# A change to a kernel

A Trainium2 kernel in raw Bass. Each change is traced through the code before it is run; then its result is given, and at the end why.

## The kernel

This version passes the check below. Parts that the changes do not touch are left out, as marked.

~~~python
from contextlib import ExitStack
import concourse.bass as bass
from concourse import mybir
ALU = mybir.AluOpType
ACT = mybir.ActivationFunctionType
AX = mybir.AxisListType
F32 = mybir.dt.float32
BF16 = mybir.dt.bfloat16
U32 = mybir.dt.uint32
P = 128
HEADS = 16
QUADS = 4
PAIRS = 2
PARTS = 3
SLOTS = PARTS * PARTS
CHUNK = 512
# ... lines 17 to 24 stand in the diff
class Signal:
    def __init__(self, sem, per, by=1):
        self.sem, self.per, self.by = sem, per, by
    def at(self, b, k):
        return (b * self.per + k + 1) * self.by
def build(nc, x, w_dq, w_uq, w_dkv, w_uk, w_uv, w_o, w_gate, w_up, w_down, out):
    B, T, C = x.shape
    LAT = w_dkv.shape[0]
    FF = w_gate.shape[0]
    HS = C // HEADS
    NT = T // P
    NC = T // CHUNK
    PER = CHUNK // P
    FT = (FF + P - 1) // P
    FTAIL = FF - (FT - 1) * P
    FB = FF // BLOCK
    CB = C // BLOCK
# ... lines 42 to 64 stand in the diff
    with ExitStack() as ctx:
        def sb(name, shape, dt=F32):
            return ctx.enter_context(nc.sbuf_tensor(name, shape, dt))
        def ps(name, shape, dt=F32):
            return ctx.enter_context(nc.psum_tensor(name, shape, dt))
        def sig(name, per=1, by=1):
            return Signal(ctx.enter_context(nc.semaphore(name)), per, by)
        ring = [ps(f"ring{i}", [P, 2, CHUNK]) for i in range(3)]
# ... lines 73 to 76 left out
        ident16 = sb("ident16", [P, P], BF16)
        mask_q = sb("mask_q", [P, P], BF16)
        mask_k = sb("mask_k", [P, P], BF16)
# ... lines 80 to 96 left out
        probs = sb("probs", [P, P_RING, 2, CHUNK])
# ... lines 98 to 108 left out
        parts3 = [sb(f"part{n}", [P, 2, T], BF16) for n in range(PARTS)]
        rest = sb("rest", [P, 2, CHUNK])
        q_op = sb("q_op", [P, HEADS, T], BF16)
        k_op = sb("k_op", [P, HEADS, T], BF16)
        v_stage = sb("v_stage", [P, NT, HEADS, HS])
        v_op = sb("v_op", [P, NT, HEADS, 32])
        MX = 2 * PAIRS * NT
        top = sb("top", [P, NC, PAIRS, 2, NT])
# ... lines 117 to 125 left out
        mv = sb("mv", [P, NT, 2])
        rstd = sb("rstd", [P, NT])
        x1 = sb("x1", [P, NT, C])
# ... lines 129 to 143 left out
        h_wide = sb("h_wide", [P, 2, FB])
        h_inv = sb("h_inv", [P, 2, FB])
        h_t = sb("h_t", [P, NT, FT, P])
        z = sb("z", [P, 2, PER, C])
# ... lines 148 to 154 stand in the diff
        ones_in = sig("ones_in")
        prep_mm = sig("prep_mm")
        prep_cp = sig("prep_cp")
        wq_v = sig("wq_v")
        wq_p = sig("wq_p")
        scale_p = sig("scale_p")
        zeroed = sig("zeroed")
        xp_in = sig("xp_in", 1, 16)
# ... lines 163 to 181 stand in the diff
        g_mm, g_exp, g_cp, u_mm, gu_v = [sig(f"g_{n}", NT) for n in ("mm", "exp", "cp", "up", "gu")]
        d_p, s_v, h_p = [sig(f"h_{n}", NT) for n in ("one", "sig", "h")]
# ... lines 184 to 190 stand in the diff
                 "gate": g_cp, "up": gu_v, "ht": ht_cp, "down": z_v}
        block = ctx.enter_context(nc.Block())
        def tile_pos(b, a, s):
            u = a + s // STEPS
            return b + u // QUADS, u % QUADS, s % STEPS
        @block.sync
        def _(sp):
            for dst, src in ((s_dq, w_dq), (s_uq, w_uq), (s_dkv, w_dkv), (s_uk, w_uk), (s_uv, w_uv), (s_o, w_o)):
                sp.dma_start(dst[:, :], src).then_inc(wt_in.sem, 16)
            sp.dma_start(xp[:, :, :], x[0].rearrange("(n p) c -> p n c", p=P)).then_inc(xp_in.sem, 16)
            sp.dma_start(r[:, :, :], x[0].rearrange("(n p) c -> p n c", p=P)).then_inc(r_in.sem, 16)
            sp.wait_ge(zeroed.sem, 7)
            sp.dma_start(k_op[ROWS:ROWS + PARTS, :, :],
# ... lines 204 to 220 stand in the diff
                    sp.dma_start(q_op[ROWS + s:ROWS + s + 1, 4 * a:4 * (a + 1), :].rearrange("o h (n q) -> o (h n) q", q=P),
                                 top_t[MX * s:MX * (s + 1), :]).then_inc(mrow_in.sem, 16)
            for n in range(2):
                scratch_out(0, n)
            for a in range(QUADS):
                operands_in(0, a)
            max_rows_in(0, 0)
            for b in range(B):
                if b > 0:
                    operands_in(b, QUADS - 1)
                if b + 1 < B:
# ... lines 232 to 260 stand in the diff
                sp.wait_ge(stored[c].sem, stored[c].at(B - 1, 0))
        @block.tensor
        def _(pe):
            pe.wait_ge(wt_in.sem, 6 * 16)
            pe.wait_ge(consts.sem, 4)
            nc.tensor.transpose(misc[0:LAT, 0:C], s_uq[:, :], ident[:, :])
            nc.tensor.transpose(misc[:, C:2 * C], s_o[:, :], ident[:, :]).then_inc(prep_mm.sem, 1)
# ... lines 268 to 270 left out
            nc.tensor.matmul(misc[0:LAT, 2 * C:3 * C], s_uv[:, :], o_t[:, :], start=True, stop=True).then_inc(prep_mm.sem, 1)
            pe.wait_ge(prep_cp.sem, 2)
            nc.tensor.matmul(misc[0:LAT, 0:C], s_uk[:, :], aq_t[:, :], start=True, stop=True)
            nc.tensor.matmul(misc[:, C:2 * C], s_dkv[:, :], ve[:, :], start=True, stop=True).then_inc(prep_mm.sem, 1)
            pe.wait_ge(prep_cp.sem, 3)
            nc.tensor.matmul(misc[:, 0:C], s_dkv[:, :], ke_t[:, :], start=True, stop=True).then_inc(prep_mm.sem, 1)
            pe.wait_ge(prep_cp.sem, 4)
            prev = [None]
            def misc_job(kind, b, k):
# ... lines 280 to 282 left out
                if kind == "xt":
                    if k == 0:
                        pe.wait_ge(xp_in.sem, xp_in.at(b, 0))
                    for n in range(PER):
                        last = nc.tensor.transpose(misc[:, n * P:(n + 1) * P], xp[:, PER * k + n, :], ident[:, :])
                    last.then_inc(xt_mm.sem, 1)
# ... lines 289 to 293 left out
                elif kind == "v":
                    for n in range(PER):
                        last = nc.tensor.matmul(misc[:, n * P:(n + 1) * P], x_t[:, (PER * k + n) * P:(PER * k + n + 1) * P],
                                                bv[:, :], start=True, stop=True)
                    last.then_inc(v_mm.sem, 1)
                elif kind == "mt":
                    pe.wait_ge(m_3.sem, m_3.at(b, k))
                    nc.tensor.transpose(misc16[0:PARTS * MX, 0:P], top_parts[:, :, :].rearrange("q s m -> q (s m)"),
                                        ident16[:, :]).then_inc(mt_mm.sem, 1)
                elif kind == "yn":
                    pe.wait_ge(yt_cp.sem, yt_cp.at(b, k))
                    for n in range(PER):
                        last = nc.tensor.transpose(misc[:, n * P:(n + 1) * P], yt[:, k % 2, n * P:(n + 1) * P], ident[:, :])
                    last.then_inc(yn_mm.sem, 1)
                elif kind == "x1t":
                    pe.wait_ge(xq_p.sem, xq_p.at(b, 0))
                    for n in range(PER):
                        t = PER * k + n
                        last = nc.tensor.transpose(misc[:, n * P:(n + 1) * P],
                                                   xq[:, CB * t:CB * (t + 1), :].rearrange("p n k -> p (n k)"), ident[:, :])
                    last.then_inc(x1t_mm.sem, 1)
                elif kind in ("gate", "up"):
                    pe.wait_ge(x1t_cp.sem, x1t_cp.at(b, k // PER))
                    w, s = (wg_t, g_mm) if kind == "gate" else (wu_t, u_mm)
                    nc.tensor.matmul(misc[:, 0:FF], xq_t[:, k * P:(k + 1) * P], w[:, :], start=True, stop=True).then_inc(s.sem, 1)
                elif kind == "ht":
                    pe.wait_ge(hq_p.sem, hq_p.at(b, k))
                    hf = hx[:, k % 2, :, :].rearrange("p n k -> p (n k)")
                    for f in range(FT):
                        w = min(P, FF - f * P)
                        last = nc.tensor.transpose(misc[0:w, f * P:(f + 1) * P], hf[:, f * P:f * P + w], ident[:, :])
                    last.then_inc(ht_mm.sem, 1)
                elif kind == "down":
                    pe.wait_ge(ht_cp.sem, ht_cp.at(b, PER * (k + 1) - 1))
                    for n in range(PER):
                        for f in range(FT):
                            w = min(P, FF - f * P)
                            last = nc.tensor.matmul(misc[:, n * P:(n + 1) * P], h_t[0:w, PER * k + n, f, :], wd_t[0:w, f, :],
                                                    start=(f == 0), stop=(f == FT - 1))
                    last.then_inc(dn_mm.sem, 1)
# ... lines 334 to 382 stand in the diff
            for s in range(STEPS + LEAD):
                if s >= 3:
                    pe.wait_ge(s_max.sem, s - 2)
                score_max(0, s // STEPS, s % STEPS, s % 3)
                if s == STEPS - 1:
                    misc_job("mt", 0, 0)
# ... lines 389 to 404 left out
            for b in range(B + 1):
                for n in range(BODY):
                    if b < B:
                        a, s = n // STEPS, n % STEPS
                        nb, na, ns = tile_pos(b, a, s + STEPS + LEAD)
                        if nb < B:
                            if n < 2 and b == 0:
                                pe.wait_ge(s_max.sem, STEPS + LEAD)
                            else:
                                pn = b * BODY + n - 2
                                pe.wait_ge(t_exp.sem, pn + 1)
                            score_max(nb, na, ns, 2 * n % 3)
                        if nb < B:
                            pe.wait_ge(s_max.sem, b * BODY + n + STEPS + LEAD)
                        else:
# ... lines 420 to 430 stand in the diff
        @block.scalar
        def _(act):
            act.wait_ge(wq_p.sem, 1)
            for n, w in ((0, w_gate), (1, w_up)):
                whole = (FT - 1) * P
                dst = wn[:, CB * FT * n:CB * FT * (n + 1), :].rearrange("p (f n) k -> p f (n k)", f=FT)
                act.dma_start(dst[:, 0:FT - 1, :], w[0:whole].rearrange("(f p) c -> p f c", p=P)).then_inc(ffw_in.sem, 16)
                act.dma_start(dst[0:FTAIL, FT - 1, :], w[whole:FF]).then_inc(ffw_in.sem, 16)
            act.dma_start(wn[:, 2 * FT * CB:, :].rearrange("p n k -> p (n k)"), w_down).then_inc(ffw_in.sem, 16)
            def copies(*pairs):
                for dst, src in pairs:
                    last = nc.scalar.copy(dst, src)
                last.then_inc(prep_cp.sem, 1)
# ... lines 444 to 450 left out
            copies((bk[:, :], misc[:, 0:C]))
            def misc_read(kind, b, k):
                if kind == "xt":
                    act.wait_ge(xt_mm.sem, xt_mm.at(b, k))
                    if b > 0:
                        act.wait_ge(v_mm.sem, v_mm.at(b - 1, 1))
                    nc.scalar.copy(x_t[:, k * CHUNK:(k + 1) * CHUNK], misc[:, :]).then_inc(xt_cp.sem, 1)
                elif kind in "qk":
# ... lines 459 to 465 stand in the diff
                    if b > 0:
                        act.wait_ge(vop_p.sem, vop_p.at(b - 1, QUADS - 1))
                    nc.scalar.copy(v_stage[:, PER * k:PER * (k + 1), :, :].rearrange("p n h d -> p (n h d)"),
                                   misc[:, :]).then_inc(v_cp.sem, 1)
                elif kind == "mt":
                    act.wait_ge(mt_mm.sem, mt_mm.at(b, k))
                    if (b, k) != (0, 0):
                        act.wait_ge(mrow_in.sem, mrow_in.at(b, PARTS * k) - 16)
                    nc.scalar.copy(top_t[:, :], misc16[0:PARTS * MX, 0:P]).then_inc(mt_cp.sem, 1)
                elif kind == "x1t":
                    act.wait_ge(x1t_mm.sem, x1t_mm.at(b, k))
                    if b > 0:
                        act.wait_ge(u_mm.sem, u_mm.at(b - 1, NT - 1))
                    nc.scalar.copy(xq_t[:, k * CHUNK:(k + 1) * CHUNK], misc[:, :]).then_inc(x1t_cp.sem, 1)
# ... lines 480 to 486 left out
                elif kind == "ht":
                    act.wait_ge(ht_mm.sem, ht_mm.at(b, k))
                    if b > 0:
                        act.wait_ge(dn_mm.sem, dn_mm.at(b - 1, k // PER))
# ... lines 491 to 507 stand in the diff
            for kind, k in (("xt", 0), ("xt", 1), ("q", 0), ("q", 1), ("k", 0), ("k", 1), ("v", 0), ("v", 1), ("mt", 0)):
                misc_read(kind, 0, k)
            for n in range(2 * FT):
                f = n % FT
                w = min(P, FF - f * P)
                dst = wg_t if n < FT else wu_t
                act.wait_ge(prep_mm.sem, 5 + n)
                copies((dst[:, f * P:f * P + w], misc[:, 0:w]))
# ... lines 516 to 518 left out
                copies((wd_t[0:w, f, :], misc[0:w, 0:P]))
            for b in range(B + 1):
                for n in range(BODY):
# ... lines 522 to 528 stand in the diff
                            out_copy(b, NC * a - 1)
                        elif a == 0 and b > 0:
                            out_copy(b - 1, QUADS * NC - 1)
                    for kind, d, k in at_step[n]:
                        if 0 <= b + d < B and (b < B or d < 0):
                            misc_read(kind, b + d, k)
        @block.vector
        def _(dve):
            nc.vector.memset(top[:, :, :, :, :], MASKED)
            dve.wait_ge(ffw_in.sem, 5 * 16)
            dve.wait_ge(wq_p.sem, 1)
            nc.vector.tensor_reduce(w_amax[:, :], wn[:, :, :], AX.X, ALU.max, apply_absolute_value=True).then_inc(wq_v.sem, 1)
            def part_rest(b, n):
                dve.wait_ge(p1_cp.sem, p1_cp.at(b, n))
                if b * 4 + n >= 2:
                    dve.wait_ge(p3_p.sem, p3_p.at(b, n) - 2)
# ... lines 545 to 557 stand in the diff
                    dve.wait_ge(m_r2.sem, b * QUADS + a)
                nc.vector.tensor_tensor(top_all[:, :], top[:, 0, :, :, :].rearrange("q p e n -> q (p e n)"),
                                        top[:, 1, :, :, :].rearrange("q p e n -> q (p e n)"), ALU.max).then_inc(m_all.sem, 1)
            for n in range(4):
                part_rest(0, n)
            for s in range(STEPS + LEAD):
                maximum(0, s // STEPS, s % STEPS, s % 3)
# ... lines 565 to 572 left out
            nc.vector.tensor_scalar(w_b[:, :, :], w_b[:, :, :], 1.0, ROUND, ALU.max, ALU.mult).then_inc(wq_v.sem, 1)
            def output(b, k):
# ... lines 575 to 577 left out
                nc.vector.reciprocal(inv[:, :, :], y4[:, :, :, HS]).then_inc(yn_inv.sem, 1)
# ... lines 579 to 581 left out
                nc.vector.tensor_tensor(yq[:, :, :, :], y4[:, :, :, 0:HS],
                                        inv[:, :, :].unsqueeze(3).to_broadcast([P, PER, 4, HS]), ALU.mult).then_inc(yn_mul.sem, 1)
                dve.wait_ge(yn_mul.sem, yn_mul.at(b, k))
                dve.wait_ge(r_in.sem, r_in.at(b, 0))
                rr = r[:, PER * c:PER * (c + 1), 4 * HS * a:4 * HS * (a + 1)]
                nc.vector.tensor_tensor(rr, rr, yq[:, :, :, :].rearrange("p n h d -> p n (h d)"), ALU.add).then_inc(yn_add.sem, 1)
            def norm_stats(b):
                dve.wait_ge(yn_add.sem, yn_add.at(b, QUADS * NC - 1))
                for t in range(NT):
                    last = nc.vector.bn_stats(stats[:, t, :], r[:, t, :])
# ... lines 592 to 604 stand in the diff
                                            ALU.max, apply_absolute_value=True).then_inc(xa_v.sem, 1)
                elif stage == 1:
                    dve.wait_ge(xw_p.sem, xw_p.at(b, 0))
                    if b > 0:
                        dve.wait_ge(xd_p.sem, xd_p.at(b - 1, 0))
                    nc.vector.reciprocal(x_inv[:, :], x_wide[:, :]).then_inc(xi_v.sem, 1)
                else:
                    dve.wait_ge(xd_p.sem, xd_p.at(b, 0))
                    if b > 0:
                        dve.wait_ge(xr_p.sem, xr_p.at(b - 1, 0))
                    nc.vector.tensor_scalar(xc[:, :, :].bitcast(U32), xq[:, :, :].bitcast(U32), 0x7F800000, None,
                                            ALU.bitwise_and).then_inc(xe_v.sem, 1)
                    dve.wait_ge(xe_v.sem, xe_v.at(b, 0))
                    nc.vector.tensor_scalar(xc[:, :, :], xc[:, :, :], 1.0, ROUND, ALU.max, ALU.mult).then_inc(xc_v.sem, 1)
            def up_product(b, t):
# ... lines 620 to 623 left out
                nc.vector.tensor_tensor(gu[:, t % 2, :], misc[:, 0:FF], gs[:, t % 2, :], ALU.mult).then_inc(gu_v.sem, 1)
            def quant_h(b, t, stage):
# ... lines 626 to 641 left out
                elif stage == 3:
# ... lines 643 to 648 left out
                    nc.vector.tensor_scalar(hc[:, n, :, :], hc[:, n, :, :], 1.0, ROUND, ALU.max, ALU.mult).then_inc(hc_v.sem, 1)
            def second_norm(b, c):
                dve.wait_ge(dn_mm.sem, dn_mm.at(b, c))
                if b > 0:
                    dve.wait_ge(stored[c].sem, stored[c].at(b - 1, 0))
                nc.vector.tensor_tensor(z[:, c, :, :], misc[:, :].rearrange("p (n c) -> p n c", n=PER),
                                        x1[:, PER * c:PER * (c + 1), :], ALU.add).then_inc(z_v.sem, 1)
                dve.wait_ge(z_v.sem, z_v.at(b, c))
                for t in range(PER):
                    last = nc.vector.bn_stats(stats2[:, t, :], z[:, c, t, :])
# ... lines 659 to 665 stand in the diff
            for b in range(B + 1):
                for n in range(BODY):
                    a, s = n // STEPS, n % STEPS
                    if b < B:
                        nb, na, ns = tile_pos(b, a, s + STEPS + LEAD)
                        if nb < B:
# ... lines 672 to 674 left out
                    for kind, d, k in at_step[n]:
                        if 0 <= b + d < B and (b < B or d < 0):
                            if kind in ("q", "k"):
                                part_rest(b + d, k + (2 if kind == "k" else 0))
                            elif kind == "yn":
                                output(b + d, k)
                            elif kind == "up":
                                up_product(b + d, k)
                            elif kind == "down":
                                second_norm(b + d, k)
# ... lines 685 to 696 stand in the diff
            for dst, value in ((ident[:, :], 0.0), (mask_q[:, :], 0.0), (mask_k[:, :], 0.0),
                               (v_op[:, :, :, HS + 1:32], 0.0), (v_op[:, :, :, HS:HS + 1], 1.0),
                               (neg_half[:, :], -0.5), (ones_row[:, :], 1.0)):
                nc.gpsimd.memset(dst, value).then_inc(zeroed.sem, 1)
# ... lines 701 to 709 left out
            select(mask_q[:, :], [[-1, P]], ALU.is_ge, MASKED)
            select(mask_k[:, :], [[1, P]], ALU.is_ge, MASKED, sign=-1)
            pool.wait_ge(consts.sem, 3)
            nc.gpsimd.tensor_copy(ident16[:, :], ident[:, :]).then_inc(consts.sem, 1)
# ... lines 714 to 720 stand in the diff
                nc.gpsimd.tensor_tensor(p3, rest[:, n % 2, :], p2, ALU.subtract).then_inc(p3_p.sem, 1)
            def values(b, a):
                pool.wait_ge(v_cp.sem, v_cp.at(b, 1))
                if b > 0:
                    pool.wait_ge(av_mm.sem, av_mm.at(b - 1, STEPS // 2 * (a + 1) - 1))
                nc.gpsimd.tensor_copy(v_op[:, :, 4 * a:4 * (a + 1), 0:HS], v_stage[:, :, 4 * a:4 * (a + 1), :]).then_inc(vop_p.sem, 1)
            def top_split(b, a):
                v, t = top_all[:, :], top_rest[:, :]
                ps_ = [top_parts[:, s, :] for s in range(PARTS)]
                pool.wait_ge(m_all.sem, m_all.at(b, a))
                if b * QUADS + a > 0:
                    pool.wait_ge(mt_mm.sem, b * QUADS + a)
                nc.gpsimd.tensor_scalar(ps_[0], v, -1.0, None, ALU.mult).then_inc(m_1.sem, 1)
# ... lines 734 to 736 left out
                nc.gpsimd.tensor_scalar(ps_[1], t, -1.0, None, ALU.mult).then_inc(m_2.sem, 1)
# ... lines 738 to 740 left out
                nc.gpsimd.tensor_scalar(ps_[2], t, -1.0, None, ALU.mult).then_inc(m_3.sem, 1)
# ... lines 742 to 747 left out
            nc.gpsimd.tensor_scalar(w_scale[:, :], w_amax[:, :], 1.0 / 6.0, 1e-12, ALU.mult, ALU.max).then_inc(scale_p.sem, 1)
            pool.wait_ge(scale_p.sem, 1)
            nc.gpsimd.tensor_scalar(w_wide[:, :], w_scale[:, :], DOWN, None, ALU.mult).then_inc(wq_p.sem, 1)
            pool.wait_ge(wq_v.sem, 2)
            nc.gpsimd.tensor_tensor(w_a[:, :, :], wn[:, :, :], w_inv[:, :].unsqueeze(2).to_broadcast([P, WB, BLOCK]),
                                    ALU.mult).then_inc(wq_p.sem, 1)
# ... lines 754 to 756 left out
            nc.gpsimd.tensor_tensor(w_a[:, :, :], w_a[:, :, :], w_b[:, :, :], ALU.subtract).then_inc(scale_p.sem, 1)
            pool.wait_ge(scale_p.sem, 3)
            nc.gpsimd.tensor_tensor(w_a[:, :, :], w_a[:, :, :], w_scale[:, :].unsqueeze(2).to_broadcast([P, WB, BLOCK]),
                                    ALU.mult).then_inc(wq_p.sem, 1)
            def rstd_of(dst, var, n, ve, rs, b, k):
# ... lines 762 to 777 stand in the diff
                pool.wait_ge(s1.sem, s1.at(b, k))
                nc.gpsimd.tensor_scalar(wide, sc_, DOWN, None, ALU.mult).then_inc(s2.sem, 1)
            def rounded(dst, magic, sc_, ready, s1, s2, s3, b, k):
                pool.wait_ge(ready.sem, ready.at(b, k))
                nc.gpsimd.tensor_tensor(dst, dst, magic, ALU.add).then_inc(s1.sem, 1)
                pool.wait_ge(s1.sem, s1.at(b, k))
                nc.gpsimd.tensor_tensor(dst, dst, magic, ALU.subtract).then_inc(s2.sem, 1)
                pool.wait_ge(s2.sem, s2.at(b, k))
                nc.gpsimd.tensor_tensor(dst, dst, sc_, ALU.mult).then_inc(s3.sem, 1)
            def quant_x(b, stage):
                sh = [P, NT * CB, BLOCK]
                if stage == 0:
                    if b > 0:
                        pool.wait_ge(xi_v.sem, xi_v.at(b - 1, 0))
                    scales(x_amax[:, :], x_sc[:, :], x_wide[:, :], xa_v, xs_p, xw_p, b, 0)
                elif stage == 1:
                    pool.wait_ge(xi_v.sem, xi_v.at(b, 0))
                    if b > 0:
                        pool.wait_ge(x1t_mm.sem, x1t_mm.at(b - 1, 1))
                    nc.gpsimd.tensor_tensor(xq[:, :, :], x1[:, :, :].rearrange("p n (m k) -> p (n m) k", k=BLOCK),
                                            x_inv[:, :].unsqueeze(2).to_broadcast(sh), ALU.mult).then_inc(xd_p.sem, 1)
                else:
                    rounded(xq[:, :, :], xc[:, :, :], x_sc[:, :].unsqueeze(2).to_broadcast(sh), xc_v, xu_p, xr_p, xq_p, b, 0)
            def ffn(b, t, stage):
# ... lines 802 to 806 left out
                elif stage == 1:
                    pool.wait_ge(s_v.sem, s_v.at(b, t))
                    pool.wait_ge(gu_v.sem, gu_v.at(b, t))
                    nc.gpsimd.tensor_tensor(hn.rearrange("p n k -> p (n k)"), gu[:, n, :], eg[:, n, :], ALU.mult).then_inc(h_p.sem, 1)
# ... lines 811 to 814 left out
                elif stage == 3:
                    pool.wait_ge(hi_v.sem, hi_v.at(b, t))
                    if g >= 2:
                        pool.wait_ge(ht_mm.sem, g - 1)
# ... lines 819 to 831 stand in the diff
                    if s == 3:
                        if a == 0 and 0 < b < B:
                            values(b, QUADS - 1)
                        elif a > 0 and b + 1 < B:
                            values(b + 1, a - 1)
                    for kind, d, k in at_step[n]:
# ... lines 838 to 855 stand in the diff
        'L0_ffn_w_gate', 'L0_ffn_w_up', 'L0_ffn_w_down']
def kernel(**inputs):
    import numpy as _np
# ... lines 859 to 863 left out
    for name in _INS:
        a = _np.ascontiguousarray(inputs[name])
        arrays[f"in_{name}_dram"] = a
        args.append(nc.dram_tensor(f"in_{name}_dram", a.shape, _mybir.dt.from_np(a.dtype), kind="ExternalInput").ap())
    shape = arrays["in_L0_attn_x_dram"].shape
    args.append(nc.dram_tensor("out_0_dram", shape, _mybir.dt.float32, kind="ExternalOutput").ap())
# ... lines 870 to 872 left out
~~~

## The check

Each version is built for the chip and then run in the instruction-level simulator with its race detector on. The run must end, and the outputs must be finite and agree with the reference within bounds. A version can fail by a data race, a semaphore race, a deadlock, NaN or inf, wrong values, a read of memory that it has not written, or a refusal by the build. The simulator fills memory that was never written with NaN and refuses most reads of bytes that still belong to an earlier tile. The race detector takes semaphore waits and drains, with what follows from them, as order. Queue order serves between TensorE's matmuls and transposes, except in the row-tile case below; on another engine it does not order a compute instruction's write after an earlier compute instruction's read, whatever the distance. It also counts as data races, when nothing orders them, two engines on one PSUM bank and 32-partition quadrant, reads included; two matmuls from different row tiles of one tiling mode into one bank and quadrant; and two Pool instructions in which different Q7 cores both read or both write the same 16 partitions, the cores being counted from each operand's start partition. A wait on an engine's compute instruction covers its earlier compute instructions. Most reads of SBUF or PSUM bytes last written under another tensor's name are refused, padding included.

## Change 1, to the kernel above

~~~diff
--- before.py
+++ after.py
@@ -17,8 +17,8 @@
 BLOCK = 16
 EPS = 1e-5
 MASKED = -1e30
-LEAD = 9
-STEPS = 24
+LEAD = 6
+STEPS = 18
 P_RING = 6
 ROUND = 1.5 * 2.0 ** 22
 DOWN = 1.0 + 2.0 ** -22
@@ -42,23 +42,38 @@
     ROWS = SLOTS * HS
     SCALE = float(HS) ** -0.5
     BODY = QUADS * STEPS
-    S_LIST = [(i, kc, p) for i in range(NT) for kc in range(i // PER + 1) for p in range(PAIRS)]
-    T_LIST = [(c, j, p) for c in range(NC) for j in range(PER * (c + 1)) for p in range(PAIRS)]
-    Q_PART = [s // PARTS for s in range(SLOTS)]
-    K_PART = [s % PARTS for s in range(SLOTS)]
+    S_LIST = [[(i, kc, p, at, n) for i, kc, at, n in tile] for p in range(PAIRS) for tile in (
+        [(3, 0, 0, 4 * P)], [(0, 0, 0, P), (2, 0, P, 3 * P)], [(1, 0, 0, 2 * P), (5, 1, 2 * P, 2 * P)],
+        [(4, 0, 0, 4 * P)], [(5, 0, 0, 4 * P)], [(6, 0, 0, 4 * P)], [(7, 0, 0, 4 * P)],
+        [(4, 1, 0, P), (6, 1, P, 3 * P)], [(7, 1, 0, 4 * P)])]
+    T_LIST = []
+    for c in range(NC):
+        first = PER * c
+        T_LIST += [[(c, j, p, 0, 4 * P)] for j in range(first + 1) for p in range(PAIRS)]
+        T_LIST += [[(c, first + 1, p, 0, 3 * P), (c, first + 3, p, 3 * P, P)] for p in range(PAIRS)]
+        T_LIST += [[(c, first + 2, p, 2 * P * p, 2 * P) for p in range(PAIRS)]]
+    W_LIST = []
+    for c in range(NC):
+        for j in [*range(PER * c + 2), PER * c + 3, PER * c + 2]:
+            where = {p: (t, at) for t, tile in enumerate(T_LIST) for cc, jj, p, at, n in tile if (cc, jj) == (c, j)}
+            W_LIST.append((max(t for t, _ in where.values()), c, j, where))
+    W_LIST.sort(key=lambda w: w[0])
+    WS = len(W_LIST)
+    FREED = [max(n + 1 for n, w in enumerate(W_LIST) if t in [x for x, _ in w[3].values()]) for t in range(STEPS)]
+    LAST_W = [max(n for n, w in enumerate(W_LIST) if w[1] == c) for c in range(NC)]
     assert len(S_LIST) == STEPS and len(T_LIST) == STEPS
-    jobs = [(4, "yn", -1, QUADS * NC - 1)]
+    jobs = [(3, "yn", -1, QUADS * NC - 1)]
     for a in range(QUADS):
-        jobs.append((STEPS * a + 13, "yn", 0, NC * a))
+        jobs.append((STEPS * a + 9, "yn", 0, NC * a))
         if a < QUADS - 1:
-            jobs.append((STEPS * a + 28, "yn", 0, NC * a + 1))
-    jobs += [(STEPS * a + 17, "mt", (a + 1) // QUADS, (a + 1) % QUADS) for a in range(QUADS)]
-    jobs += [(6, "xt", 1, 0), (7, "xt", 1, 1), (9, "q", 1, 0), (10, "q", 1, 1), (11, "k", 1, 0),
-             (12, "k", 1, 1), (15, "v", 1, 0), (16, "v", 1, 1)]
-    jobs += [(19, "x1t", -1, 0), (20, "x1t", -1, 1)]
+            jobs.append((STEPS * a + 21, "yn", 0, NC * a + 1))
+    jobs += [(STEPS * a + 14, "mt", (a + 1) // QUADS, (a + 1) % QUADS) for a in range(QUADS)]
+    jobs += [(2, "xt", 1, 0), (4, "xt", 1, 1), (5, "q", 1, 0), (7, "q", 1, 1), (8, "k", 1, 0),
+             (10, "k", 1, 1), (11, "v", 1, 0), (12, "v", 1, 1)]
+    jobs += [(13, "x1t", -1, 0), (14, "x1t", -1, 1)]
     for t in range(NT):
-        jobs += [(21 + 8 * t, "gate", -1, t), (22 + 8 * t, "up", -1, t), (32 + 8 * t, "ht", -1, t)]
-    jobs += [(61, "down", -1, 0), (92, "down", -1, 1)]
+        jobs += [(15 + 6 * t, "gate", -1, t), (16 + 6 * t, "up", -1, t), (24 + 6 * t, "ht", -1, t)]
+    jobs += [(45, "down", -1, 0), (69, "down", -1, 1)]
     order = {k: n for n, k in enumerate(["yn", "mt", "xt", "q", "k", "v", "x1t", "down", "ht", "up", "gate"])}
     jobs.sort(key=lambda j: (j[0], order[j[1]]))
     at_step = [[(kind, d, k) for s, kind, d, k in jobs if s == n] for n in range(BODY)]
@@ -148,7 +163,7 @@
         stats2 = sb("stats2", [P, PER, 6])
         mv2 = sb("mv2", [P, PER, 2])
         rstd2 = sb("rstd2", [P, PER])
-        scratch = {w: nc.dram_tensor(f"scratch_{w}", [B, C, SLOTS, T], BF16, kind="Internal").ap() for w in "qk"}
+        scratch = {w: nc.dram_tensor(f"scratch_{w}", [B, C, PARTS, T], BF16, kind="Internal").ap() for w in "qk"}
         wt_in = sig("wt_in")
         ffw_in = sig("ffw_in")
         consts = sig("consts")
@@ -163,19 +178,19 @@
         r_in = sig("r_in", 1, 16)
         xt_mm, xt_cp = sig("xt_mm", 2), sig("xt_cp", 2)
         qk_mm, p1_cp, r1_v, p2_p, p3_p = sig("qk_mm", 4), sig("p1_cp", 4), sig("r1_v", 4), sig("p2_p", 4), sig("p3_p", 4)
-        scr = [sig(f"scr_{n}", SLOTS, 16) for n in "qk"]
-        op_in = [sig(f"op_in{a}", 2, 16) for a in range(QUADS)]
+        scr = [sig(f"scr_{n}", PARTS, 16) for n in "qk"]
+        op_in = [sig(f"op_in{a}", PARTS + SLOTS, 16) for a in range(QUADS)]
         v_mm, v_cp, vop_p = sig("v_mm", 2), sig("v_cp", 2), sig("vop_p", QUADS)
         s_mm, s_max = sig("s_mm", BODY), sig("s_max", BODY)
         m_all, m_1, m_r1, m_2, m_r2, m_3 = [sig(f"m_{n}", QUADS) for n in ("all", "1", "r1", "2", "r2", "3")]
         mt_mm, mt_cp = sig("mt_mm", QUADS), sig("mt_cp", QUADS)
         mrow_in = sig("mrow_in", QUADS * PARTS, 16)
         t_mm, t_exp = sig("t_mm", BODY), sig("t_exp", BODY)
-        av_mm = sig("av_mm", BODY // 2)
+        av_mm = sig("av_mm", QUADS * WS)
         yt_cp = sig("yt_cp", QUADS * NC)
         yn_mm, yn_inv, yn_mul, yn_add = [sig(f"yn_{n}", QUADS * NC) for n in ("mm", "inv", "mul", "add")]
         ln_st, ln_mv, ln_ve, ln_rs = sig("ln_st", 1), sig("ln_mv", 1), sig("ln_ve", 1), sig("ln_rs", 1)
-        x1_p = sig("x1_p", 1)
+        x1_v = sig("x1_v", 1)
         xa_v, xs_p, xw_p, xi_v, xd_p, xe_v, xc_v, xu_p, xr_p, xq_p = [
             sig(f"x_{n}", 1) for n in ("amax", "scale", "wide", "inv", "div", "exp", "magic", "up", "round", "quant")]
         x1t_mm, x1t_cp = sig("x1t_mm", 2), sig("x1t_cp", 2)
@@ -184,7 +199,7 @@
         ha_v, hs_p, hw_p, hi_v, hd_p, he_v, hc_v, hu_p, hr_p, hq_p = [
             sig(f"hq_{n}", NT) for n in ("amax", "scale", "wide", "inv", "div", "exp", "magic", "up", "round", "quant")]
         ht_mm, ht_cp = sig("ht_mm", NT), sig("ht_cp", NT)
-        dn_mm, z_v, z_st, z_mv, z_ve, z_rs, fin_p = [
+        dn_mm, z_v, z_st, z_mv, z_ve, z_rs, fin_v = [
             sig(f"dn_{n}", 2) for n in ("mm", "z", "stats", "mv", "ve", "rstd", "fin")]
         stored = [sig(f"stored{c}", 1, 16) for c in range(2)]
         frees = {"yn": yn_mul, "mt": mt_cp, "xt": xt_cp, "q": r1_v, "k": r1_v, "v": v_cp, "x1t": x1t_cp,
@@ -204,17 +219,22 @@
                          ones_row[:, :].unsqueeze(1).to_broadcast([PARTS, HEADS, T])).then_inc(ones_in.sem, 16)
             def scratch_out(b, n):
                 sp.wait_ge(p3_p.sem, p3_p.at(b, 2 * n + 1))
-                for slot, part in enumerate((Q_PART, K_PART)[n]):
-                    sp.dma_start(scratch["qk"[n]][b, :, slot], parts3[part][:, n, :]).then_inc(scr[n].sem, 16)
+                for part in range(PARTS):
+                    sp.dma_start(scratch["qk"[n]][b, :, part], parts3[part][:, n, :]).then_inc(scr[n].sem, 16)
             def operands_in(b, a):
                 if a == 0:
                     for s in scr:
-                        sp.wait_ge(s.sem, s.at(b, SLOTS - 1))
+                        sp.wait_ge(s.sem, s.at(b, PARTS - 1))
                 if b > 0:
                     sp.wait_ge(t_mm.sem, t_mm.at(b - 1, STEPS * (a + 1) - 1))
-                for which, dst in (("q", q_op), ("k", k_op)):
-                    sp.dma_start(dst[0:ROWS, 4 * a:4 * (a + 1), :],
-                                 scratch[which][b, 4 * HS * a:4 * HS * (a + 1)].rearrange("(h d) s t -> (d s) h t", d=HS)).then_inc(op_in[a].sem, 16)
+                rows = HS * PARTS
+                q, k = [scratch[w][b, 4 * HS * a:4 * HS * (a + 1)].rearrange("(h d) s t -> d s h t", d=HS) for w in "qk"]
+                for i in range(PARTS):
+                    sp.dma_start(k_op[rows * i:rows * (i + 1), 4 * a:4 * (a + 1), :],
+                                 k.rearrange("d s h t -> (d s) h t")).then_inc(op_in[a].sem, 16)
+                    for j in range(PARTS):
+                        sp.dma_start(q_op[rows * i + j:rows * (i + 1):PARTS, 4 * a:4 * (a + 1), :],
+                                     q[:, i]).then_inc(op_in[a].sem, 16)
             def max_rows_in(b, a):
                 sp.wait_ge(mt_cp.sem, mt_cp.at(b, a))
                 for s in range(PARTS):
@@ -232,29 +252,28 @@
                     sp.wait_ge(xt_mm.sem, xt_mm.at(b, 1))
                     sp.dma_start(xp[:, :, :], x[b + 1].rearrange("(n p) c -> p n c", p=P)).then_inc(xp_in.sem, 16)
                 if b > 0:
-                    sp.wait_ge(x1_p.sem, x1_p.at(b - 1, 0))
+                    sp.wait_ge(x1_v.sem, x1_v.at(b - 1, 0))
                     sp.dma_start(r[:, :, :], x[b].rearrange("(n p) c -> p n c", p=P)).then_inc(r_in.sem, 16)
+                max_rows_in(b, 1)
                 if b + 1 < B:
                     for n in range(2):
                         scratch_out(b + 1, n)
-                max_rows_in(b, 1)
-                if b + 1 < B:
                     operands_in(b + 1, 0)
                 max_rows_in(b, 2)
                 if b + 1 < B:
                     operands_in(b + 1, 1)
                 if b > 0:
-                    sp.wait_ge(fin_p.sem, fin_p.at(b - 1, 0))
+                    sp.wait_ge(fin_v.sem, fin_v.at(b - 1, 0))
                     sp.dma_start(out[b - 1, 0:CHUNK].rearrange("(n p) c -> p n c", p=P), z[:, 0, :, :]).then_inc(stored[0].sem, 16)
                 max_rows_in(b, 3)
                 if b + 1 < B:
                     operands_in(b + 1, 2)
                     max_rows_in(b + 1, 0)
                 if b > 0:
-                    sp.wait_ge(fin_p.sem, fin_p.at(b - 1, 1))
+                    sp.wait_ge(fin_v.sem, fin_v.at(b - 1, 1))
                     sp.dma_start(out[b - 1, CHUNK:T].rearrange("(n p) c -> p n c", p=P), z[:, 1, :, :]).then_inc(stored[1].sem, 16)
             for c in range(2):
-                sp.wait_ge(fin_p.sem, fin_p.at(B - 1, c))
+                sp.wait_ge(fin_v.sem, fin_v.at(B - 1, c))
                 sp.dma_start(out[B - 1, c * CHUNK:(c + 1) * CHUNK].rearrange("(n p) c -> p n c", p=P),
                              z[:, c, :, :]).then_inc(stored[c].sem, 16)
             for c in range(2):
@@ -334,49 +353,47 @@
                 index = k + (2 if kind == "k" else 0)
                 prev[0] = (frees[kind], b, index)
             def score_max(b, a, s, slot):
-                i, kc, p = S_LIST[s]
                 if s == 0:
-                    pe.wait_ge(op_in[a].sem, op_in[a].at(b, 1))
-                n = min(CHUNK, P * (i + 1) - CHUNK * kc)
-                diag = kc == i // PER
+                    pe.wait_ge(op_in[a].sem, op_in[a].at(b, PARTS + SLOTS - 1))
                 for e in range(2):
-                    head = 4 * a + 2 * p + e
-                    last = nc.tensor.matmul(ring[slot][:, e, 0:n], q_op[0:ROWS, head, i * P:(i + 1) * P],
-                                            k_op[0:ROWS, head, kc * CHUNK:kc * CHUNK + n], start=True, stop=not diag)
-                    if diag:
-                        last = nc.tensor.matmul(ring[slot][:, e, n - P:n], ident16[:, :], mask_q[:, :],
-                                                start=False, stop=True)
+                    for i, kc, p, at, n in S_LIST[s]:
+                        head = 4 * a + 2 * p + e
+                        diag = kc == i // PER
+                        last = nc.tensor.matmul(ring[slot][:, e, at:at + n], q_op[0:ROWS, head, i * P:(i + 1) * P],
+                                                k_op[0:ROWS, head, kc * CHUNK:kc * CHUNK + n], start=True, stop=not diag)
+                        if diag:
+                            last = nc.tensor.matmul(ring[slot][:, e, at + n - P:at + n], ident16[:, :], mask_q[:, :],
+                                                    start=False, stop=True)
                 last.then_inc(s_mm.sem, 1)
             def score_probs(b, a, s, slot):
-                c, j, p = T_LIST[s]
                 if s == 0:
                     pe.wait_ge(mrow_in.sem, mrow_in.at(b, PARTS * (a + 1) - 1))
                     pe.wait_ge(ones_in.sem, 16)
-                lo = max(0, P * j - CHUNK * c)
-                n = CHUNK - lo
-                diag = j >= PER * c
                 rows = ROWS + PARTS
                 for e in range(2):
-                    head = 4 * a + 2 * p + e
-                    last = nc.tensor.matmul(ring[slot][:, e, 0:n], k_op[0:rows, head, j * P:(j + 1) * P],
-                                            q_op[0:rows, head, c * CHUNK + lo:(c + 1) * CHUNK], start=True, stop=not diag)
-                    if diag:
-                        last = nc.tensor.matmul(ring[slot][:, e, 0:P], ident16[:, :], mask_k[:, :], start=False, stop=True)
+                    for c, j, p, at, n in T_LIST[s]:
+                        head = 4 * a + 2 * p + e
+                        diag = j >= PER * c
+                        last = nc.tensor.matmul(ring[slot][:, e, at:at + n], k_op[0:rows, head, j * P:(j + 1) * P],
+                                                q_op[0:rows, head, (c + 1) * CHUNK - n:(c + 1) * CHUNK],
+                                                start=True, stop=not diag)
+                        if diag:
+                            last = nc.tensor.matmul(ring[slot][:, e, at:at + P], ident16[:, :], mask_k[:, :],
+                                                    start=False, stop=True)
                 last.then_inc(t_mm.sem, 1)
-            def weigh(b, a, s):
-                c, j, p = T_LIST[s]
-                n = STEPS * a + s
-                if s == 1:
+            def weigh(b, a, w):
+                t, c, j, where = W_LIST[w]
+                if w == 0:
                     pe.wait_ge(vop_p.sem, vop_p.at(b, a))
                 if j == 0 and (b, a, c) != (0, 0, 0):
-                    k = NC * a + c
-                    pe.wait_ge(yt_cp.sem, yt_cp.at(b, k) - 1)
-                pe.wait_ge(t_exp.sem, t_exp.at(b, n))
+                    pe.wait_ge(yt_cp.sem, yt_cp.at(b, NC * a + c) - 1)
+                pe.wait_ge(t_exp.sem, t_exp.at(b, STEPS * a + t))
                 lo = max(0, P * j - CHUNK * c)
                 for q in range(4):
+                    tile, at = where[q // 2]
                     last = nc.tensor.matmul(yt_ps[32 * q:32 * (q + 1), lo:CHUNK], v_op[:, j, 4 * a + q, :],
-                                            probs[:, (n - 1 + q // 2) % P_RING, q % 2, 0:CHUNK - lo],
-                                            start=(j == 0), stop=(j == PER * (c + 1) - 1))
+                                            probs[:, (STEPS * a + tile) % P_RING, q % 2, at:at + CHUNK - lo],
+                                            start=(j == 0), stop=(w in LAST_W))
                 last.then_inc(av_mm.sem, 1)
             for kind, k in (("xt", 0), ("xt", 1), ("q", 0), ("q", 1), ("k", 0), ("k", 1), ("v", 0), ("v", 1)):
                 misc_job(kind, 0, k)
@@ -420,11 +437,13 @@
                             pe.wait_ge(s_max.sem, B * BODY)
                             pe.wait_ge(t_exp.sem, b * BODY + n - 2)
                         score_probs(b, a, s, (2 * n + 1) % 3)
-                    m = n - 2
-                    if n % 2 == 1 and m > 0 and b < B:
-                        weigh(b, m // STEPS, m % STEPS)
-                    elif n % 2 == 1 and m < 0 and b > 0:
-                        weigh(b - 1, QUADS - 1, STEPS + m)
+                    for w, (t, _, _, _) in enumerate(W_LIST):
+                        if n % STEPS == (t + 2) % STEPS:
+                            g = n - t - 2
+                            if g >= 0 and b < B:
+                                weigh(b, g // STEPS, w)
+                            elif g < 0 and b > 0:
+                                weigh(b - 1, QUADS - 1, w)
                     for kind, d, k in at_step[n]:
                         if 0 <= b + d < B and (b < B or d < 0):
                             misc_job(kind, b + d, k)
@@ -459,7 +478,7 @@
                     n = k + (2 if kind == "k" else 0)
                     act.wait_ge(qk_mm.sem, qk_mm.at(b, n))
                     if b > 0:
-                        act.wait_ge(scr[n // 2].sem, scr[n // 2].at(b - 1, SLOTS - 1))
+                        act.wait_ge(scr[n // 2].sem, scr[n // 2].at(b - 1, PARTS - 1))
                     nc.scalar.copy(parts3[0][:, n // 2, k * CHUNK:(k + 1) * CHUNK], misc[:, :]).then_inc(p1_cp.sem, 1)
                 elif kind == "v":
                     act.wait_ge(v_mm.sem, v_mm.at(b, k))
@@ -491,17 +510,15 @@
                     nc.scalar.copy(h_t[:, k, 0:FT - 1, :].rearrange("p f t -> p (f t)"), misc[:, 0:(FT - 1) * P])
                     nc.scalar.copy(h_t[0:FTAIL, k, FT - 1, :], misc[0:FTAIL, (FT - 1) * P:FT * P]).then_inc(ht_cp.sem, 1)
             def exps(b, a, s):
-                c, j, p = T_LIST[s]
                 n = STEPS * a + s
-                lo = max(0, P * j - CHUNK * c)
                 act.wait_ge(t_mm.sem, t_mm.at(b, n))
-                g = b * BODY + n
-                if g >= P_RING:
-                    act.wait_ge(av_mm.sem, (g - P_RING) // 2 + 1)
-                nc.scalar.activation(probs[:, n % P_RING, :, 0:CHUNK - lo], ring[(2 * n + 1) % 3][:, :, 0:CHUNK - lo],
+                g = b * BODY + n - P_RING
+                if g >= 0:
+                    act.wait_ge(av_mm.sem, g // STEPS * WS + FREED[g % STEPS])
+                nc.scalar.activation(probs[:, n % P_RING, :, :], ring[(2 * n + 1) % 3][:, :, :],
                                      ACT.Exp, scale=SCALE).then_inc(t_exp.sem, 1)
             def out_copy(b, k):
-                act.wait_ge(av_mm.sem, av_mm.at(b, (k // NC) * STEPS // 2 + (3 if k % NC == 0 else 11)))
+                act.wait_ge(av_mm.sem, av_mm.at(b, k // NC * WS + LAST_W[k % NC]))
                 if b * QUADS * NC + k >= 2:
                     act.wait_ge(yn_mm.sem, yn_mm.at(b, k) - 2)
                 nc.scalar.copy(yt[:, k % 2, :], yt_ps[:, :]).then_inc(yt_cp.sem, 1)
@@ -522,7 +539,7 @@
                     a, s = n // STEPS, n % STEPS
                     if b < B:
                         exps(b, a, s)
-                    if s == 10 and b < B:
+                    if s == 7 and b < B:
                         out_copy(b, NC * a)
                     if s == 2:
                         if a > 0 and b < B:
@@ -545,13 +562,13 @@
                 nc.vector.tensor_tensor(rest[:, n % 2, :], misc[:, :],
                                         parts3[0][:, n // 2, n % 2 * CHUNK:(n % 2 + 1) * CHUNK], ALU.subtract).then_inc(r1_v.sem, 1)
             def maximum(b, a, s, slot):
-                i, kc, p = S_LIST[s]
-                n = min(CHUNK, P * (i + 1) - CHUNK * kc)
                 g = b * BODY + STEPS * a + s
                 dve.wait_ge(s_mm.sem, g + 1)
                 if s == 0 and g > 0:
                     dve.wait_ge(m_all.sem, b * QUADS + a)
-                nc.vector.tensor_reduce(top[:, kc, p, :, i], ring[slot][:, :, 0:n], AX.X, ALU.max).then_inc(s_max.sem, 1)
+                for i, kc, p, at, n in S_LIST[s]:
+                    last = nc.vector.tensor_reduce(top[:, kc, p, :, i], ring[slot][:, :, at:at + n], AX.X, ALU.max)
+                last.then_inc(s_max.sem, 1)
             def combine(b, a):
                 dve.wait_ge(s_max.sem, b * BODY + STEPS * (a + 1))
                 if b * QUADS + a > 0:
@@ -592,13 +609,28 @@
                 last.then_inc(ln_st.sem, 1)
                 dve.wait_ge(ln_st.sem, ln_st.at(b, 0))
                 if b > 0:
-                    dve.wait_ge(x1_p.sem, x1_p.at(b - 1, 0))
+                    dve.wait_ge(x1_v.sem, x1_v.at(b - 1, 0))
                 for t in range(NT):
                     last = nc.vector.bn_aggr(mv[:, t, :], stats[:, t, :])
                 last.then_inc(ln_mv.sem, 1)
+            def first_norm(b):
+                dve.wait_ge(ln_rs.sem, ln_rs.at(b, 0))
+                if b > 0:
+                    dve.wait_ge(xd_p.sem, xd_p.at(b - 1, 0))
+                    dve.wait_ge(z_v.sem, z_v.at(b - 1, 1))
+                for t in range(NT):
+                    last = nc.vector.tensor_scalar(x1[:, t, :], r[:, t, :], mv[:, t, 0:1], rstd[:, t:t + 1],
+                                                   ALU.subtract, ALU.mult)
+                last.then_inc(x1_v.sem, 1)
+            def last_norm(b, c):
+                dve.wait_ge(z_rs.sem, z_rs.at(b, c))
+                for t in range(PER):
+                    last = nc.vector.tensor_scalar(z[:, c, t, :], z[:, c, t, :], mv2[:, t, 0:1], rstd2[:, t:t + 1],
+                                                   ALU.subtract, ALU.mult)
+                last.then_inc(fin_v.sem, 1)
             def quant_x(b, stage):
                 if stage == 0:
-                    dve.wait_ge(x1_p.sem, x1_p.at(b, 0))
+                    dve.wait_ge(x1_v.sem, x1_v.at(b, 0))
                     if b > 0:
                         dve.wait_ge(xs_p.sem, xs_p.at(b - 1, 0))
                     nc.vector.tensor_reduce(x_amax[:, :], x1[:, :, :].rearrange("p n (m k) -> p (n m) k", k=BLOCK), AX.X,
@@ -659,7 +691,7 @@
                 last.then_inc(z_st.sem, 1)
                 dve.wait_ge(z_st.sem, z_st.at(b, c))
                 if b * 2 + c > 0:
-                    dve.wait_ge(fin_p.sem, b * 2 + c)
+                    dve.wait_ge(fin_v.sem, b * 2 + c)
                 for t in range(PER):
                     last = nc.vector.bn_aggr(mv2[:, t, :], stats2[:, t, :])
                 last.then_inc(z_mv.sem, 1)
@@ -685,12 +717,16 @@
                     if b > 0:
                         if n == 4:
                             norm_stats(b - 1)
-                        if n in (9, 11, 14):
-                            quant_x(b - 1, (9, 11, 14).index(n))
-                        for stage, at in enumerate((23, 25, 27, 29)):
-                            t, m = divmod(n - at, 8)
+                        if n == 5:
+                            first_norm(b - 1)
+                        if n in (5, 7, 9):
+                            quant_x(b - 1, (5, 7, 9).index(n))
+                        for stage, at in enumerate((18, 20, 21, 22)):
+                            t, m = divmod(n - at, 6)
                             if m == 0 and 0 <= t < NT:
                                 quant_h(b - 1, t, stage)
+                        if n in (46, 70):
+                            last_norm(b - 1, (46, 70).index(n))
         @block.gpsimd
         def _(pool):
             nc.gpsimd.memset(wn[:, :, :], 0.0).then_inc(wq_p.sem, 1)
@@ -714,7 +750,7 @@
             def parts(b, n):
                 pool.wait_ge(r1_v.sem, r1_v.at(b, n))
                 if b > 0:
-                    pool.wait_ge(scr[n // 2].sem, scr[n // 2].at(b - 1, SLOTS - 1))
+                    pool.wait_ge(scr[n // 2].sem, scr[n // 2].at(b - 1, PARTS - 1))
                 p2, p3 = [t[:, n // 2, n % 2 * CHUNK:(n % 2 + 1) * CHUNK] for t in parts3[1:]]
                 nc.gpsimd.tensor_copy(p2, rest[:, n % 2, :]).then_inc(p2_p.sem, 1)
                 pool.wait_ge(p2_p.sem, p2_p.at(b, n))
@@ -762,16 +798,6 @@
                 nc.gpsimd.tensor_scalar(dst, var, EPS, None, ALU.add).then_inc(ve.sem, 1)
                 pool.wait_ge(ve.sem, ve.at(b, k))
                 nc.gpsimd.tensor_tensor(dst, dst, neg_half[:, 0:n], ALU.pow).then_inc(rs.sem, 1)
-                pool.wait_ge(rs.sem, rs.at(b, k))
-            def first_norm(b):
-                pool.wait_ge(ln_mv.sem, ln_mv.at(b, 0))
-                rstd_of(rstd[:, :], mv[:, :, 1], NT, ln_ve, ln_rs, b, 0)
-                if b > 0:
-                    pool.wait_ge(z_v.sem, z_v.at(b - 1, 1))
-                for t in range(NT):
-                    last = nc.gpsimd.tensor_scalar(x1[:, t, :], r[:, t, :], mv[:, t, 0:1], rstd[:, t:t + 1],
-                                                   ALU.subtract, ALU.mult)
-                last.then_inc(x1_p.sem, 1)
             def scales(amax, sc_, wide, ready, s1, s2, b, k):
                 pool.wait_ge(ready.sem, ready.at(b, k))
                 nc.gpsimd.tensor_scalar(sc_, amax, 1.0 / 6.0, 1e-12, ALU.mult, ALU.max).then_inc(s1.sem, 1)
@@ -819,13 +845,6 @@
                     nc.gpsimd.tensor_tensor(hxn, hn, h_inv[:, n, :].unsqueeze(2).to_broadcast(sh), ALU.mult).then_inc(hd_p.sem, 1)
                 else:
                     rounded(hxn, hc[:, n, :, :], h_sc[:, n, :].unsqueeze(2).to_broadcast(sh), hc_v, hu_p, hr_p, hq_p, b, t)
-            def last_norm(b, c):
-                pool.wait_ge(z_mv.sem, z_mv.at(b, c))
-                rstd_of(rstd2[:, :], mv2[:, :, 1], PER, z_ve, z_rs, b, c)
-                for t in range(PER):
-                    last = nc.gpsimd.tensor_scalar(z[:, c, t, :], z[:, c, t, :], mv2[:, t, 0:1], rstd2[:, t:t + 1],
-                                                   ALU.subtract, ALU.mult)
-                last.then_inc(fin_p.sem, 1)
             for b in range(B + 1):
                 for n in range(BODY):
                     a, s = n // STEPS, n % STEPS
@@ -838,18 +857,20 @@
                         if kind in ("q", "k") and b + 1 < B:
                             parts(b + 1, k + (2 if kind == "k" else 0))
                         if kind == "down" and b > 0:
-                            last_norm(b - 1, k)
+                            pool.wait_ge(z_mv.sem, z_mv.at(b - 1, k))
+                            rstd_of(rstd2[:, :], mv2[:, :, 1], PER, z_ve, z_rs, b - 1, k)
                     if b < B:
                         nb, na, ns = tile_pos(b, a, s + STEPS + LEAD)
                         if nb < B and ns == STEPS - 1:
                             top_split(nb, na)
                     if b > 0:
                         if n == 4:
-                            first_norm(b - 1)
-                        if n in (9, 11, 14):
-                            quant_x(b - 1, (9, 11, 14).index(n))
-                        for stage, at in enumerate((22, 24, 26, 28, 30)):
-                            t, m = divmod(n - at, 8)
+                            pool.wait_ge(ln_mv.sem, ln_mv.at(b - 1, 0))
+                            rstd_of(rstd[:, :], mv[:, :, 1], NT, ln_ve, ln_rs, b - 1, 0)
+                        if n in (6, 7, 9):
+                            quant_x(b - 1, (6, 7, 9).index(n))
+                        for stage, at in enumerate((16, 19, 20, 21, 22)):
+                            t, m = divmod(n - at, 6)
                             if m == 0 and 0 <= t < NT:
                                 ffn(b - 1, t, stage)
 _INS = ['L0_attn_x', 'L0_attn_W_dq', 'L0_attn_W_uq', 'L0_attn_W_dkv', 'L0_attn_W_uk', 'L0_attn_W_uv', 'L0_attn_W_o',
~~~

### Trace

1. Hunks in order.
 - Constants: LEAD 9→6, STEPS 24→18.
 - S_LIST/T_LIST become lists of packed tiles; W_LIST, WS, FREED, LAST_W are new; the job table is re-timed.
 - The scratch DRAM middle axis goes SLOTS→PARTS; `scr` per 9→3; `op_in` per 2→12; `av_mm` per BODY//2→QUADS*WS; `x1_p`→`x1_v`, `fin_p`→`fin_v`.
 - sync: 3 stores per operand, 3 k plus 9 q loads into `k_op`/`q_op`, and scratch_out moved after max_rows_in(b, 1).
 - tensor: score_max, score_probs, weigh and its dispatch (`ring`, `yt_ps`, `probs`).
 - scalar: exps reads all of `ring`; the out_copy waits change.
 - vector: several reduces per tile; first_norm and last_norm arrive.
 - gpsimd: those norms leave, and the stage steps are re-timed.

2. List lengths. S_LIST has 9 tiles for each of 2 p, 18. T_LIST has 2+2+1=5 for c=0 and 10+2+1=13 for c=1, 18. The assert holds. W_LIST has 4+8=12, so WS=12. By max tile: w0 t1, w1 and w2 t3, w3 t4, w4 t6, w5 t8, w6 t10, w7 t12, w8 t14, w9 and w10 t16, w11 t17. LAST_W=[3, 11].

3. Does packing two groups into one bank break accumulation? In score_probs each (c, j, p) group runs its start matmul and then its mask matmul before the next start. The Trainium skill's PSUM page says a first_mm clears bits and not data, so finished columns survive. For i=5, kc=1, n is 6P-4P=2P at 2P, which fits. Each T tile fills 512 columns (3P+P, 2P+2P or 4P), so exps over `ring[...][:, :, :]` reads no unwritten column. The yt_ps group starts at j=0 over all 512 columns and stops at w3 or w11. Sound.

4. Ring slots. STEPS+LEAD=24 is a multiple of 3, so prologue slots s%3 meet 2*n%3 at n=0. At n=1 probs takes slot 0 after s_max>=25. At n=2 score_max takes slot 1 after exp 0. BODY=72 keeps the phase. These are ordered.

5. Operand rows. HS=8 and rows=24. k_op row 24i+3d+s holds k part s; `q_op[rows*i+j:rows*(i+1):PARTS]` names 8 rows 24i+j+3d holding q part i. All nine products appear. Merging (d s) works because the d stride is 3T and s is 3 steps of T. Twelve DMAs add 192, and `op_in[a].at(b, 11)` asks (12b+12)*16. The DMA steps partitions only in dim 0. The `t_mm` wait for (b-1, a) precedes the overwrite.

6. Could the new sync order hang? max_rows_in(b, 1) needs mt at n=14; scratch_out(b+1) needs parts at n=5..10; operands_in(b+1, 0) is needed by score_max at n=48. operands_in(b, 3) waits for the end of body b-1 and is needed at n=30. Store 0 waits for last_norm at n=46, before mrow (b, 3) is needed at n=54. No cycle appears.

7. weigh dispatch: w0 at n=3, w3 at n=6, w8 at n=16, w9 and w10 at n=18, w11 at n=19; for a=3 the last three fall at n=0, 0, 1 of the next body. exps(n) waits FREED of tile n-6: tile 2 is freed by w2 at n=5, ahead of exp 8. out_copy at s=7 waits index 12a+3, at s=2 index 12a+11. Both count correctly.

8. Norms. DVE first_norm waits ln_rs, which Pool raises after ln_mv. The removed z_v wait reappears in it, and `xd_p.at(b - 1, 0)` covers Pool's earlier read of x1. rstd is rewritten only after ln_mv, itself behind x1_v. last_norm waits z_rs, and mv2 is protected by fin_v. The quant steps alternate Pool 4, DVE 5, Pool 6, DVE 7, Pool 7, DVE 9, Pool 9, without a loop. The ffn stages 16/18/19/20/21/22 and ht at 24 likewise run forward.

9. `av_mm` changed its count per quad from 12 (24//2) to WS=12, while STEPS//2 is now 9. Which users still count by STEPS? The untouched line in values is
`pool.wait_ge(av_mm.sem, av_mm.at(b - 1, STEPS // 2 * (a + 1) - 1))`.
It guards the write `v_op[:, :, 4 * a:4 * (a + 1), 0:HS]` against weigh(b-1, a), which reads `v_op[:, j, 4 * a + q, :]`. Numbers for b=1:
 - a=0: index 8, value 9; the last reader is index 11, value 12.
 - a=1: value 18 against 24.
 - a=2: value 27 against 36.
 - a=3: value 36 against 48.

10. Does another wait cover values(1, 0)? It runs on Pool in body 0 at n=21 (`a > 0 and b + 1 < B`, s==3). Earlier Pool waits there on other engines are r1_v and scr of parts up to n=10, m_all(0, 1) at n=11 and mt_mm(0, 0). `v_cp.at(1, 1)` comes from PE's v job at n=12. The ffn stages need b>0, so body 0 has none. Nothing reaches PE past w8 at n=16. The weigh calls w9, w10, w11 at n=18 and 19 read v_op j=5, 7, 6, heads 0..3, in all eight HS columns that Pool writes.

11. Is it only nominal? PE must still run score_probs and wait for exps 16 and 17 between w8 and w11, while Pool has little queued ahead. Pool's copy can land first and give batch 0 the values of batch 1. For a=1 at n=39 the wait reaches index 17, which is w5 of quad 1 at PE n=26, while its last reader is at n=37. Pool's latest other link is top_split at n=29. For a=3 the wait reaches index 35, PE n=55, while readers run to n=1 of the next body. The gap recurs.

12. The next reader's side, `vop_p.at(b, a)` at w==0, orders Pool before the later weigh only; it does not order the old reads before the write. This needs B>1, which the xt jobs for batch b+1 suggest; the shape itself is not printed.

13. Weighing: lists, PSUM packing, DMA counts and norms close. The uncovered write-after-read on v_op, Pool against TensorE, rests on printed lines and is present on every schedule for the race detector. Wrong values could follow from it, but the unordered access is met first. Expected failure: a data race on v_op.

Verdict before the run: it fails with a data race (chance of passing: 4 in 100).

### Result

The version failed with a data race.

~~~text
RaceCondition: Single-core race (core 0)
READ(v_op) without proper synchronization with prior op WRITE(v_op) which is Pool instruction #54, but this READ is only synchronized with Pool instructions through #53.
Prior Instruction I-8946 :  PL TensorCopy wait:S[av_mm]>=9 out=[dt.float32@v_op_set:[[4096, 128], [512, 8], [32, 4], [1, 8]]] in=[dt.float32@v_stage_set:[[1024, 128], [128, 8], [1, 32]]]  update:S[vop_p]++1
Current Instruction I-898 :  PE Matmult wait:S[t_exp]>=17 out=[dt.float32@yt_ps_set+128:[[512, 32], [1, 384]]] in=[dt.float32@probs_set+3072:[[6144, 128], [1, 384]], dt.float32@v_op_set+2560:[[4096, 128], [1, 32]]] start_tensor_calc=False stop_tensor_calc=False tile_size=(128, 32) tile_position=(0, 0) 
~~~

## Trying a fix

Step 9 found this fault. The Pool TensorCopy with `wait:S[av_mm]>=9` is its a=0 case, `values(1, 0)`. The PE Matmult, with `t_exp>=17` and `v_op_set+2560`, is w9 of step 10: j=5, head 0. Counting by `WS` makes the wait 12.

~~~diff
--- before.py
+++ after.py
@@ -759,5 +759,5 @@
                 pool.wait_ge(v_cp.sem, v_cp.at(b, 1))
                 if b > 0:
-                    pool.wait_ge(av_mm.sem, av_mm.at(b - 1, STEPS // 2 * (a + 1) - 1))
+                    pool.wait_ge(av_mm.sem, av_mm.at(b - 1, WS * (a + 1) - 1))
                 nc.gpsimd.tensor_copy(v_op[:, :, 4 * a:4 * (a + 1), 0:HS], v_stage[:, :, 4 * a:4 * (a + 1), :]).then_inc(vop_p.sem, 1)
             def top_split(b, a):
~~~

Each `values` copy now waits for w11, the last reader of its quad: 12, 24, 36 and 48 for batch 0. PE issues w11 at step 18a+1, the Pool copy stands at 18a+3, and the next batch's w0 comes later, so no cycle appears. The other printed `av_mm` waits already count by WS. The remaining risk is a second race in the re-timed feed-forward stages, whose left-out lines this race may have hidden. Chance of passing: 86 in 100.

The patched version passed the check.

The run confirms that the mended count closes the reported race and that no other fault stops this check; the patched version was not run on a chip. It cures the fault, gives up no intended part, and adds only the order that the last readers need. The forecast's "Each `values` copy now waits for w11" is false for b=0, which has no such wait. Its "18a+1" and "18a+3" hold for the loop's a; for quad a they are 18a+19 and 18a+21.

## Why change 1 failed

The rule that decides the case is that an overwrite must be ordered after the last earlier read of the bytes that it replaces. It comes from the check's race detector, which takes semaphore waits as order, and from the code of `values` and `weigh`. Before the change, `STEPS // 2` was 24 // 2 = 12, equal to the `weigh` calls per quad, so the wait covered all of them. After it, `weigh` still runs `WS` = 12 times per quad, but `STEPS // 2` is 9.

A chip would be exposed too: the Trainium skill's overview says that engines synchronise only through semaphores. The damage there was not run.

The trace in hindsight. Step 9 decided it, and step 10 rightly ruled out the other Pool waits.

Step 11 has one false number: "w5 of quad 1 at PE n=26". w5 has t=8, so it runs at n = 18 + 8 + 2 = 28. The gap to the last reader at n=37 remains.

The message gives the write as the prior operation, which bears out step 11's order. Step 12's doubt about B>1 is settled, since the reported wait is issued only for b > 0. The later quads' gaps were not reported, but the patched version closes them by the same line.

To carry over. When a change gives a semaphore a new number of increments per stage, or changes a constant from which its waits are counted, recount every wait on it, including untouched lines that spell the count through a constant such as `STEPS // 2`. Here the count per quad stayed 12 and only the constant moved. Check that each value that guards an overwrite reaches the last reader of the overwritten bytes, unless other order already covers that reader.
